# Extra Vector-engine waits in the Hyena convolution's forward quarter sums and inverse quarter outputs

A Trainium2 kernel in raw Bass, reviewed for correctness before it was run.

## The reference

~~~python
import numpy as np
import jax
import jax.numpy as jnp
def _softmax(x, axis=-1):
    return jax.nn.softmax(x, axis=axis)
def _gelu(x):
    return jax.nn.gelu(x, approximate=True)
def _silu(x):
    return jax.nn.silu(x)
def _sigmoid(x):
    return jax.nn.sigmoid(x)
def _layernorm(x, axis=-1, eps=1e-05):
    m = jnp.mean(x, axis=axis, keepdims=True)
    v = jnp.var(x, axis=axis, keepdims=True)
    return (x - m) / jnp.sqrt(v + eps)
def _scatter_add(tgt, idx, src, axis=0):
    return tgt.at[idx].add(src)
def _segment_sum(src, seg, n):
    return jax.ops.segment_sum(src, seg, n)
kernel_name = 'mk_decoder_postln_d1_seqx_r4_fa65c1'
def setup_inputs(seed: int=0):
    np.random.seed(seed)
    _w = jnp.asarray
    def _rec_inputs():
        import jax
        import jax.numpy as jnp
        _rk = jax.random.key(seed)
        x = 7.22e-05 + 1 * jax.random.normal(jax.random.fold_in(_rk, 1), (4, 1024, 256), jnp.float32)
        _lenS = 1024 - jax.random.randint(jax.random.fold_in(_rk, 7), (4,), 0, max(1, 1024 // 4) + 1, jnp.int32)
        _lenS2 = 64 - jax.random.randint(jax.random.fold_in(_rk, 8), (4,), 0, max(1, 64 // 4) + 1, jnp.int32)
        _ctx_1024P = jax.random.normal(jax.random.fold_in(_rk, 11), (4, 16, 256), jnp.float32)
        _ctx_1024c = jax.random.dirichlet(jax.random.fold_in(_rk, 511), 0.3 * jnp.ones((16,), jnp.float32), (4, 64))
        _ctx_1024t = jnp.einsum('bsk,bkd->bsd', _ctx_1024c, _ctx_1024P)
        _ctx_1024t = _ctx_1024t * jax.lax.rsqrt(jnp.mean(jnp.square(_ctx_1024t)) + 1e-12) * 0.953939
        ctx_1024 = 4.13588e-05 + 0.999923 * (_ctx_1024t + 0.3 * jax.random.normal(jax.random.fold_in(_rk, 611), (4, 64, 256), jnp.float32))
        return (x, ctx_1024)
    x, ctx_1024 = _rec_inputs()
    def _L0_attn_setup():
        import jax, jax.numpy as jnp
        import numpy as np
        EMB_DIM = 33
        FREQ = 10.0
        ORDER = 2
        def _hyena_filter(L, D, w1, b1, w2, b2, filt_bias, filt_decay):
            t = jnp.linspace(0.0, 1.0, L)[:, None]
            bands = jnp.linspace(0.0, EMB_DIM - 1.0, EMB_DIM)[None, :]
            pe = jnp.sin(t * bands * FREQ)
            h = jnp.sin(FREQ * (pe @ w1.T + b1)) @ w2.T + b2
            h = h.reshape(L, ORDER, D).transpose(1, 2, 0)
            t_window = jnp.linspace(0.0, 1.0, L)[None, None, :]
            decay = jnp.exp(-jnp.exp(filt_decay)[..., None] * t_window)
            h = h * decay + filt_bias[..., None]
            return h * (1.0 / L)
        def _depthwise_conv3(x, w, b):
            xp = jnp.pad(x, ((0, 0), (0, 0), (1, 1)))
            return w[:, 0, None] * xp[:, :, :-2] + w[:, 1, None] * xp[:, :, 1:-1] + w[:, 2, None] * xp[:, :, 2:] + b[:, None]
        key = jax.random.key(seed)
        ks = jax.random.split(key, 8)
        B, L, D = (2, 1024, 256)
        OD = (ORDER + 1) * D
        std = 0.02
        return {'u': jax.random.normal(ks[0], (B, L, D), jnp.float32), 'w_in': jax.random.normal(ks[1], (OD, D), jnp.float32) * std, 'b_in': jnp.zeros((OD,), jnp.float32), 'conv_w': jax.random.normal(ks[2], (OD, 3), jnp.float32) * std, 'conv_b': jnp.zeros((OD,), jnp.float32), 'w1': jax.random.normal(ks[3], (64, EMB_DIM), jnp.float32) * std, 'b1': jnp.zeros((64,), jnp.float32), 'w2': jax.random.normal(ks[4], (ORDER * D, 64), jnp.float32) * std, 'b2': jnp.zeros((ORDER * D,), jnp.float32), 'filt_bias': jnp.zeros((ORDER, D), jnp.float32), 'filt_decay': jnp.ones((ORDER, D), jnp.float32) * -3.0, 'w_out': jax.random.normal(ks[5], (D, D), jnp.float32) * std, 'b_out': jnp.zeros((D,), jnp.float32)}
    _L0_attn_all = _L0_attn_setup()
    _L0_attn_in = {k: v for k, v in _L0_attn_all.items() if k in ('w_in', 'b_in', 'conv_w', 'conv_b', 'w1', 'b1', 'w2', 'b2', 'filt_bias', 'filt_decay', 'w_out', 'b_out')}
    del _L0_attn_all
    def _L0_xattn_setup():
        import jax, jax.numpy as jnp
        import numpy as np
        import math
        B, S, D, H = (4, 512, 256, 16)
        DH = D // H
        def _split_heads(x):
            b, s, _ = x.shape
            return x.reshape(b, s, H, DH).transpose(0, 2, 1, 3)
        key = jax.random.key(seed)
        ks = jax.random.split(key, 12)
        sc = 1.0 / math.sqrt(D)
        return {'x_q': jax.random.normal(ks[0], (B, S, D), jnp.float32), 'x_kv': jax.random.normal(ks[1], (B, S, D), jnp.float32), 'W_q': jax.random.normal(ks[2], (D, D), jnp.float32) * sc, 'b_q': jnp.zeros((D,), jnp.float32), 'W_k': jax.random.normal(ks[3], (D, D), jnp.float32) * sc, 'b_k': jnp.zeros((D,), jnp.float32), 'W_v': jax.random.normal(ks[4], (D, D), jnp.float32) * sc, 'b_v': jnp.zeros((D,), jnp.float32), 'W_out': jax.random.normal(ks[5], (D, D), jnp.float32) * sc, 'b_out': jnp.zeros((D,), jnp.float32)}
    _L0_xattn_all = _L0_xattn_setup()
    _L0_xattn_in = {k: v for k, v in _L0_xattn_all.items() if k in ('W_q', 'b_q', 'W_k', 'b_k', 'W_v', 'b_v', 'W_out', 'b_out')}
    del _L0_xattn_all
    def _L0_ffn_setup():
        import jax, jax.numpy as jnp
        import numpy as np
        HIDDEN = 256
        INNER = 1024
        def _weight_quant(w):
            scale = 1.0 / jnp.clip(jnp.mean(jnp.abs(w)), 1e-05)
            wq = jnp.clip(jnp.round(w * scale), -1.0, 1.0) / scale
            return w + jax.lax.stop_gradient(wq - w)
        def _act_quant(x):
            scale = 127.0 / jnp.clip(jnp.max(jnp.abs(x), axis=-1, keepdims=True), 1e-05)
            xq = jnp.clip(jnp.round(x * scale), -128.0, 127.0) / scale
            return x + jax.lax.stop_gradient(xq - x)
        def _bitlinear(x, w):
            return jnp.einsum('bsi,oi->bso', _act_quant(x), _weight_quant(w))
        key = jax.random.key(seed)
        k0, k1, k2, k3 = jax.random.split(key, 4)
        x = jax.random.normal(k0, (4, 512, HIDDEN), dtype=jnp.float32)
        w_gate = jax.random.normal(k1, (INNER, HIDDEN), dtype=jnp.float32) / np.sqrt(HIDDEN)
        w_up = jax.random.normal(k2, (INNER, HIDDEN), dtype=jnp.float32) / np.sqrt(HIDDEN)
        w_down = jax.random.normal(k3, (HIDDEN, INNER), dtype=jnp.float32) / np.sqrt(INNER)
        return {'x': x, 'w_gate': w_gate, 'w_up': w_up, 'w_down': w_down}
    _L0_ffn_all = _L0_ffn_setup()
    _L0_ffn_in = {k: v for k, v in _L0_ffn_all.items() if k in ('w_gate', 'w_up', 'w_down')}
    del _L0_ffn_all
    return {'x': x, 'ctx_1024': ctx_1024, 'L0_attn_w_in': _L0_attn_in['w_in'], 'L0_attn_b_in': _L0_attn_in['b_in'], 'L0_attn_conv_w': _L0_attn_in['conv_w'], 'L0_attn_conv_b': _L0_attn_in['conv_b'], 'L0_attn_w1': _L0_attn_in['w1'], 'L0_attn_b1': _L0_attn_in['b1'], 'L0_attn_w2': _L0_attn_in['w2'], 'L0_attn_b2': _L0_attn_in['b2'], 'L0_attn_filt_bias': _L0_attn_in['filt_bias'], 'L0_attn_filt_decay': _L0_attn_in['filt_decay'], 'L0_attn_w_out': _L0_attn_in['w_out'], 'L0_attn_b_out': _L0_attn_in['b_out'], 'L0_xattn_W_q': _L0_xattn_in['W_q'], 'L0_xattn_b_q': _L0_xattn_in['b_q'], 'L0_xattn_W_k': _L0_xattn_in['W_k'], 'L0_xattn_b_k': _L0_xattn_in['b_k'], 'L0_xattn_W_v': _L0_xattn_in['W_v'], 'L0_xattn_b_v': _L0_xattn_in['b_v'], 'L0_xattn_W_out': _L0_xattn_in['W_out'], 'L0_xattn_b_out': _L0_xattn_in['b_out'], 'L0_ffn_w_gate': _L0_ffn_in['w_gate'], 'L0_ffn_w_up': _L0_ffn_in['w_up'], 'L0_ffn_w_down': _L0_ffn_in['w_down']}
def reference(x, ctx_1024, L0_attn_w_in, L0_attn_b_in, L0_attn_conv_w, L0_attn_conv_b, L0_attn_w1, L0_attn_b1, L0_attn_w2, L0_attn_b2, L0_attn_filt_bias, L0_attn_filt_decay, L0_attn_w_out, L0_attn_b_out, L0_xattn_W_q, L0_xattn_b_q, L0_xattn_W_k, L0_xattn_b_k, L0_xattn_W_v, L0_xattn_b_v, L0_xattn_W_out, L0_xattn_b_out, L0_ffn_w_gate, L0_ffn_w_up, L0_ffn_w_down):
    import jax
    import jax.numpy as jnp
    def _L0_attn_ref(u, w_in, b_in, conv_w, conv_b, w1, b1, w2, b2, filt_bias, filt_decay, w_out, b_out):
        import jax, jax.numpy as jnp
        import numpy as np
        EMB_DIM = 33
        FREQ = 10.0
        ORDER = 2
        def _hyena_filter(L, D, w1, b1, w2, b2, filt_bias, filt_decay):
            t = jnp.linspace(0.0, 1.0, L)[:, None]
            bands = jnp.linspace(0.0, EMB_DIM - 1.0, EMB_DIM)[None, :]
            pe = jnp.sin(t * bands * FREQ)
            h = jnp.sin(FREQ * (pe @ w1.T + b1)) @ w2.T + b2
            h = h.reshape(L, ORDER, D).transpose(1, 2, 0)
            t_window = jnp.linspace(0.0, 1.0, L)[None, None, :]
            decay = jnp.exp(-jnp.exp(filt_decay)[..., None] * t_window)
            h = h * decay + filt_bias[..., None]
            return h * (1.0 / L)
        def _depthwise_conv3(x, w, b):
            xp = jnp.pad(x, ((0, 0), (0, 0), (1, 1)))
            return w[:, 0, None] * xp[:, :, :-2] + w[:, 1, None] * xp[:, :, 1:-1] + w[:, 2, None] * xp[:, :, 2:] + b[:, None]
        B, L, D = u.shape
        res = u @ w_in.T + b_in
        res = res.transpose(0, 2, 1)
        res = _depthwise_conv3(res, conv_w, conv_b)
        res = res.reshape(B, ORDER + 1, D, L)
        x = res[:, :-1]
        v = res[:, -1]
        h = _hyena_filter(L, D, w1, b1, w2, b2, filt_bias, filt_decay)
        n_fft = 2 * L
        for n in range(ORDER):
            v_fft = jnp.fft.rfft(v, n=n_fft, axis=-1)
            h_fft = jnp.fft.rfft(h[n], n=n_fft, axis=-1)
            y = jnp.fft.irfft(v_fft * h_fft, n=n_fft, axis=-1)[..., :L]
            v = y * x[:, n]
        return v.transpose(0, 2, 1) @ w_out.T + b_out
    def _L0_xattn_ref(x_q, x_kv, W_q, b_q, W_k, b_k, W_v, b_v, W_out, b_out):
        import jax, jax.numpy as jnp
        import numpy as np
        import math
        B, S, D, H = (4, 512, 256, 16)
        DH = D // H
        def _split_heads(x):
            b, s, _ = x.shape
            return x.reshape(b, s, H, DH).transpose(0, 2, 1, 3)
        q = x_q @ W_q.T + b_q
        k = x_kv @ W_k.T + b_k
        v = x_kv @ W_v.T + b_v
        qh, kh, vh = (_split_heads(q), _split_heads(k), _split_heads(v))
        scale = 1.0 / math.sqrt(DH)
        scores = jnp.einsum('bhqd,bhkd->bhqk', qh, kh) * scale
        attn = jax.nn.softmax(scores, axis=-1)
        ctx = jnp.einsum('bhqk,bhkd->bhqd', attn, vh)
        ctx = ctx.transpose(0, 2, 1, 3).reshape(x_q.shape[0], x_q.shape[1], D)
        return ctx @ W_out.T + b_out
    def _L0_ffn_ref(x, w_gate, w_up, w_down):
        import jax, jax.numpy as jnp
        import numpy as np
        HIDDEN = 256
        INNER = 1024
        def _weight_quant(w):
            scale = 1.0 / jnp.clip(jnp.mean(jnp.abs(w)), 1e-05)
            wq = jnp.clip(jnp.round(w * scale), -1.0, 1.0) / scale
            return w + jax.lax.stop_gradient(wq - w)
        def _act_quant(x):
            scale = 127.0 / jnp.clip(jnp.max(jnp.abs(x), axis=-1, keepdims=True), 1e-05)
            xq = jnp.clip(jnp.round(x * scale), -128.0, 127.0) / scale
            return x + jax.lax.stop_gradient(xq - x)
        def _bitlinear(x, w):
            return jnp.einsum('bsi,oi->bso', _act_quant(x), _weight_quant(w))
        gate = jax.nn.silu(_bitlinear(x, w_gate))
        up = _bitlinear(x, w_up)
        return _bitlinear(gate * up, w_down)
    x = _layernorm(x + _L0_attn_ref(x, L0_attn_w_in, L0_attn_b_in, L0_attn_conv_w, L0_attn_conv_b, L0_attn_w1, L0_attn_b1, L0_attn_w2, L0_attn_b2, L0_attn_filt_bias, L0_attn_filt_decay, L0_attn_w_out, L0_attn_b_out), axis=-1)
    x = _layernorm(x + _L0_xattn_ref(x, ctx_1024, L0_xattn_W_q, L0_xattn_b_q, L0_xattn_W_k, L0_xattn_b_k, L0_xattn_W_v, L0_xattn_b_v, L0_xattn_W_out, L0_xattn_b_out), axis=-1)
    x = _layernorm(x + _L0_ffn_ref(x, L0_ffn_w_gate, L0_ffn_w_up, L0_ffn_w_down), axis=-1)
    return x
_drawn_inputs = setup_inputs
def setup_inputs(seed=0):
    import zlib
    import numpy as np
    out = dict(_drawn_inputs(seed))
    spreads = {'L0_attn_b_in': (0.0, 0.8),
     'L0_attn_conv_b': (0.0, 0.8),
     'L0_attn_b1': (0.0, 0.8),
     'L0_attn_b2': (0.0, 0.8),
     'L0_attn_filt_bias': (0.0, 0.8),
     'L0_attn_filt_decay': (-3.0, 0.6),
     'L0_attn_b_out': (0.0, 0.1),
     'L0_xattn_b_q': (0.0, 0.379),
     'L0_xattn_b_k': (0.0, 0.8),
     'L0_xattn_b_v': (0.0, 0.1),
     'L0_xattn_b_out': (0.0, 0.1)}
    factors = {'L0_attn_w_in': 8.0,
     'L0_attn_conv_w': 8.0,
     'L0_attn_w1': 8.0,
     'L0_attn_w2': 8.0,
     'L0_attn_w_out': 8.0}
    for name, (base, spread) in spreads.items():
        noise = np.random.default_rng([zlib.crc32(name.encode()), seed]).standard_normal(out[name].shape)
        drawn = base * np.exp(spread * noise) if base else spread * noise
        out[name] = jnp.asarray(drawn.astype(out[name].dtype))
    for name, factor in factors.items():
        out[name] = (out[name] * factor).astype(out[name].dtype)
    return out
~~~

## The kernel before

This version failed with a data race:

~~~text
RaceCondition: Single-core race (core 0)
WRITE(sums_c) without proper synchronization with prior op READ(sums_c) which is DVE instruction #34, but this WRITE is only synchronized with DVE instructions through #31.
Prior Instruction I-1911 : DVE TensorScalarPtr out=[dt.float32@z_cplx_set+512:[[3072, 128], [1, 512]]] in=[dt.float32@turned_c_set:[[1024, 128], [1, 512]], -0.7071067690849304, dt.float32@sums_c_set:[[2048, 128], [512, 2], [1, 256]]] op0=AluOpType.mult reverse0=False op1=AluOpType.add reverse1=False apply_transpose=False is_tensor_scalar_addr=False is_scalar_tensor_tensor=True is_tensor_tensor_scan=False negate_second_output=False  update:S[z_ready]++1
Current Instruction I-1915 : DVE TensorScalarPtr out=[dt.float32@sums_c_set:[[2048, 128], [1, 512]]] in=[dt.float32@sums_c_set+512:[[2048, 128], [1, 512]], -0.7071067690849304, dt.float32@spec_y_set:[[4096, 128], [512, 2], [1, 256]]] op0=AluOpType.mult reverse0=False op1=AluOpType.add reverse1=False apply_transpose=False is_tensor_scalar_addr=False is_scalar_tensor_tensor=True is_tensor_tensor_scan=False negate_second_output=False  update:S[vec_seq]++1
~~~

Parts that the change does not touch are left out, as marked.

~~~python
from contextlib import ExitStack
import numpy as np
import concourse.bass as bass
from concourse import mybir
F32 = mybir.dt.float32
BF16 = mybir.dt.bfloat16
I16 = mybir.dt.int16
ALU = mybir.AluOpType
ACT = mybir.ActivationFunctionType
AX_X = mybir.AxisListType.X
B, L, D = 4, 1024, 256
NTOK = B * L
NCTX = 64
HEADS, DH = 16, 16
INNER = 1024
ORDER = 2
EMB = 33
HID = 64
P = 128
DT = D // P
LN_EPS = 1e-5
FREQ = 10.0
N = 2 * L
Q = L // 4
MT = Q // P
ROOT_HALF = float(np.float32(np.sqrt(0.5)))
# ... lines 27 to 29 left out
BANKS = 8
J_RES0, J_RES4 = 2, 3
COMPLEX_STEPS = {0: 2, 2: 1, 3: 5}
F_C0, F_SN0, F_S0, F_CN0, F_C4, F_S4 = 0, 2, 4, 6, 8, 10
F_COMPLEX = {2: 12, 1: 18, 5: 24}
F_BLOCKS = 30
I_COMPLEX = {2: 0, 1: 4 * 2 * P, 5: 8 * 2 * P}
I_RES0, I_RES4 = 12 * 2 * P, 12 * 2 * P + 2 * Q
I_COLS = 12 * 2 * P + 4 * Q
MAGIC = 12582912.0
TWO_PI_HI = 6.28125
TWO_PI_MID = float(np.float32(2 * np.pi - 6.28125))
TWO_PI_LO = float(np.float32(2 * np.pi - 6.28125 - float(np.float32(2 * np.pi - 6.28125))))
PI_CLAMP = 3.1415925
G_OUT = 4
# ... lines 45 to 93 left out
class Ticks:
    def __init__(self, per_step, before=0):
        self.per_step, self.before, self.k, self.step = per_step, before, 0, 0
    def tick(self):
        self.k += 1
        return self.now()
    def now(self):
        return self.before + self.per_step * self.step + self.k
    def begin(self, step):
        self.step, self.k = step, 0
def hyena(nc, d, x1_dram):
    with ExitStack() as ctx:
        def sb(name, shape, dt=F32):
            return ctx.enter_context(nc.sbuf_tensor(name, shape, dt))
        def sem(name):
            return ctx.enter_context(nc.semaphore(name))
# ... lines 110 to 154 left out
        PS = [ctx.enter_context(nc.psum_tensor(f"bank{i}", [P, 512], F32)) for i in range(8)]
        FB, IB = PS[0:4], PS[4:8]
        I_2, I_0, I_1, I_5 = range(4)
        QUARTERS = (0, 2, 1, 3)
# ... lines 159 to 163 left out
        decay_ready = sem("decay_ready"); h_mm = sem("h_mm"); h_used = sem("h_used")
        z_ready = sem("z_ready"); fwd_done = sem("fwd_done"); h_evac = sem("h_evac")
        prod_done = sem("prod_done"); y_ready = sem("y_ready"); inv_done = sem("inv_done")
        i_evac = sem("i_evac"); yb_used = sem("yb_used")
        gated = sem("gated")
        tr_done = sem("tr_done"); xq_evac = sem("xq_evac")
        proj_done = sem("proj_done"); res_evac = sem("res_evac"); mid_tap = sem("mid_tap")
        conv_done = sem("conv_done"); out_mm = sem("out_mm"); out_used = sem("out_used"); biased = sem("biased")
        var_ready = sem("var_ready"); rstd_ready = sem("rstd_ready"); x1_ready = sem("x1_ready")
        TILES = (4, 5, 0, 1, 2, 3)
        GROUPS = L // P // G_OUT
# ... lines 175 to 216 left out
        def _(pe):
# ... lines 218 to 239 left out
            def fwd(u):
                for q in range(4):
                    pe.wait_ge(z_ready, 4 * (u + ORDER) + q + 1)
                    if q >= 2:
                        pe.wait_ge(prod_done, 8 * u + 2 * (q - 2) + 2)
# ... lines 245 to 310 left out
            for n in range(ORDER):
                for q in range(4):
                    pe.wait_ge(z_ready, 4 * n + q + 1)
                    if n == 0 and q == 0:
                        pe.wait_ge(h_used, L // P)
# ... lines 316 to 328 left out
            def batch(b, last_one, first):
# ... lines 330 to 332 left out
                if not last_one:
                    pe.wait_ge(ld_xt, 16 * (b + 2))
                    pe.wait_ge(prod_done, 8 * (u + 1))
                    if not first:
                        pe.wait_ge(out_used, 4 * b)
                    project(b + 1, 0, 4)
                    pe.wait_ge(res_evac, 12 * (b + 1) + 4)
                pe.wait_ge(gated, 2 * (u + 1))
                if last_one:
                    pe.wait_ge(prod_done, 8 * (u + 1))
                    pe.wait_ge(out_used, 4 * b)
                turn(x0_t)
                if not last_one:
                    pe.wait_ge(i_evac, 4 * (2 * u + 2))
                    project(b + 1, 4, 12)
                fwd(u + 1)
                if not last_one:
                    pe.wait_ge(res_evac, 12 * (b + 2))
                inv(u + 1, 0)
                if not last_one:
                    pe.wait_ge(conv_done, 6 * (b + 1) + 2)
                    pe.wait_ge(prod_done, 8 * (u + 2))
                    turn(v_t)
                inv(u + 1, 1)
                if not last_one:
                    fwd(u + 2)
                    pe.wait_ge(prod_done, 8 * (u + 3))
                pe.wait_ge(gated, 2 * (u + 2))
                out_project(b)
            batch(0, False, True)
            with pe.Fori(1, B - 1) as b:
                batch(b, False, False)
            batch(B - 1, True, False)
        @block.scalar
        def _(act):
            fn = nc.scalar.activation
            seq = Ticks(0)
            act.wait_ge(ld_filter, 16 * 8)
            fn(decay_rate, decay_rate, ACT.Exp).then_inc(act_seq, 1)
            act.wait_ge(sin_arg, 1)
            fn(hid[0:HID, :], arg, ACT.Sin).then_inc(hid_ready, 1)
            act.wait_ge(act_seq, 1)
            for i in range(L // P):
                if i >= 2:
                    act.wait_ge(h_used, i - 1)
                fn(decay[:, i % 2, :], decay_rate, ACT.Exp, scale=neg_t[:, i:i + 1]).then_inc(decay_ready, 1)
            for n in range(ORDER):
                for q in range(4):
                    act.wait_ge(fwd_done, 4 * n + q + 1)
                    if q == 1:
                        fn(spec_h0[:, n, :], IB[0][:, :], ACT.Copy)
                    for k in range(2):
                        last = fn(spec_h[:, n, 2 * q + k, :], FB[2 * (q % 2) + k][:, :], ACT.Copy)
                    last.then_inc(h_evac, 1)
            def evac_rows(b, t_from, t_to, first=False):
                for t in range(t_from, t_to):
                    if not (first and t < 2):
                        act.wait_ge(conv_done, 6 * b + t - 1)
                    for c in range(2):
                        act.wait_ge(proj_done, 12 * b + 2 * t + c + 1)
                        fn(res[:, t % 2, 1 + c * 512:1 + (c + 1) * 512], proj_bank(2 * t + c)[:, :], ACT.Identity,
                           bias=b_in[:, TILES[t]:TILES[t] + 1]).then_inc(res_evac, 1)
                    act.wait_ge(res_evac, 12 * b + 2 * t + 2)
                    dst = (v_t[:, t, :] if t < 2 else x0_t[:, t - 2, :] if t < 4
                           else x1_t[:, b % 2, t - 4, :])
                    fn(dst, res[:, t % 2, 1:L + 1], ACT.Identity, bias=conv_b[:, TILES[t]:TILES[t] + 1],
                       scale=conv_w[:, TILES[t], 1:2]).then_inc(mid_tap, 1)
            def evac_turn(u):
                for n, a in enumerate(QUARTERS):
                    act.wait_ge(tr_done, 4 * u + n + 1)
                    fn(xq[:, a, :, :], FB[a][:, :].rearrange("p (m d) -> p m d", m=MT), ACT.Copy)\
                        .then_inc(xq_evac, 1)
            def evac_inverse(u, h, first=False):
                i = 2 * u + h
                if not first:
                    act.wait_ge(yb_used, i)
                for bank in (I_2, I_0, I_1, I_5):
                    act.wait_ge(inv_done, 4 * i + bank + 1)
                    last = fn(yb[:, bank, :], IB[bank][:, :], ACT.Copy)
                    if bank != I_0:
                        n, factor = {I_2: (0, ROOT_HALF), I_1: (1, COS_8), I_5: (2, COS_8)}[bank]
                        last = fn(yc[:, n, :], IB[bank][:, 2 * P:4 * P], ACT.Copy, scale=factor)
                    last.then_inc(i_evac, 1)
            act.wait_ge(ld_main, 16 * 7)
            act.wait_ge(consts_set, 2)
            act.wait_ge(z_ready, 4 * ORDER)
            evac_rows(0, 0, 6, first=True)
            evac_turn(0)
            def batch(b, last_one, first):
                u = 2 * b
                evac_inverse(u, 0, first)
                evac_inverse(u, 1)
                if not last_one:
                    if not first:
                        act.wait_ge(out_mm, 4 * b)
                    evac_rows(b + 1, 0, 2)
                act.wait_ge(z_ready, 4 * (u + ORDER) + 4)
                evac_turn(u + 1)
                if not last_one:
                    act.wait_ge(tr_done, 4 * (u + 2))
                    evac_rows(b + 1, 2, 6)
                evac_inverse(u + 1, 0)
                if not last_one:
                    act.wait_ge(z_ready, 4 * (u + 1 + ORDER) + 4)
                    evac_turn(u + 2)
                evac_inverse(u + 1, 1)
            batch(0, False, True)
            with act.Fori(1, B - 1) as b:
                batch(b, False, False)
            batch(B - 1, True, False)
        @block.gpsimd
        def _(pool):
            nc.gpsimd.memset(res[:], 0.0).then_inc(consts_set, 1)
            nc.gpsimd.memset(half_neg[:], -0.5).then_inc(consts_set, 1)
            def add_products(u, first=False):
                for j in range(BANKS):
                    pool.wait_ge(prod_done, 8 * u + j + 1)
                    if j == 0 and not first:
                        pool.wait_ge(inv_done, 8 * u)
                    s = 2 * (j % 2)
                    nc.gpsimd.tensor_tensor(spec_y[:, j, 0:D], prod[:, s, 0:D], prod[:, s + 1, D:2 * D], ALU.subtract)
                    nc.gpsimd.tensor_tensor(spec_y[:, j, D:2 * D], prod[:, s + 1, 0:D], prod[:, s, D:2 * D], ALU.add)\
                        .then_inc(y_ready, 1)
            def rstd_groups(b):
                for g in range(GROUPS):
                    pool.wait_ge(ld_xtok, 16 * (GROUPS * b + g + 1))
                    nc.gpsimd.tensor_tensor(x_tok[:], x_tok[:], b_out[:].unsqueeze(1).broadcast_to([P, G_OUT, D]),
                                            ALU.add).then_inc(biased, 1)
                    pool.wait_ge(var_ready, GROUPS * b + g + 1)
                    nc.gpsimd.tensor_tensor(rstd[:, :], rstd[:, :], half_neg[:, :], ALU.pow).then_inc(rstd_ready, 1)
            pool.wait_ge(z_ready, 4 * ORDER)
            pool.wait_ge(consts_set, 2)
            add_products(0, first=True)
            def batch(b, last_one):
                add_products(2 * b + 1)
                if not last_one:
                    add_products(2 * b + 2)
                rstd_groups(b)
            with pool.Fori(0, B - 1) as b:
                batch(b, False)
            batch(B - 1, True)
        @block.vector
        def _(dve):
            tt = nc.vector.tensor_tensor
            ts = nc.vector.tensor_scalar
            stt = nc.vector.scalar_tensor_tensor
            seq = Ticks(0)
            nc.vector.memset(hid[HID:HID + 1, :], 1.0).then_inc(hid_ready, 1)
            dve.wait_ge(ld_filter, 16 * 8)
            dve.wait_ge(hid_mm, 1)
            for c in range(2):
                ts(arg[:, c * 512:(c + 1) * 512], IB[c][0:HID, :], b1[:, 0:1], FREQ, ALU.add, ALU.mult)\
                    .then_inc(vec_seq, 1)
                seq.tick()
            dve.wait_ge(vec_seq, seq.now())
            ts(turns, arg, 1.0 / (2 * np.pi), MAGIC, ALU.mult, ALU.add).then_inc(vec_seq, 1)
            dve.wait_ge(vec_seq, seq.tick())
            ts(turns, turns, MAGIC, None, ALU.subtract).then_inc(vec_seq, 1)
            dve.wait_ge(vec_seq, seq.tick())
            for part in (TWO_PI_HI, TWO_PI_MID, TWO_PI_LO):
                stt(arg, turns, -part, arg, ALU.mult, ALU.add).then_inc(vec_seq, 1)
                dve.wait_ge(vec_seq, seq.tick())
            ts(arg, arg, PI_CLAMP, -PI_CLAMP, ALU.min, ALU.max).then_inc(sin_arg, 1)
            for i in range(L // P):
                dve.wait_ge(h_mm, i + 1)
                dve.wait_ge(decay_ready, i + 1)
                tt(h_time[:, i, :], FB[i % 4][:, :], decay[:, i % 2, :], ALU.mult).then_inc(h_used, 1)
                dve.wait_ge(h_used, i + 1)
                tt(h_time[:, i, :], h_time[:, i, :], filt_bias, ALU.add).then_inc(vec_seq, 1)
                seq.tick()
            dve.wait_ge(vec_seq, seq.now())
            def quarter_sums(x0, x1, x2, x3, s, n_seq, evacuated=None):
                r2, r5, r1 = sums_c[:, 0], sums_c[:, 0], sums_c[:, 1]
                hi = 1
                def signal(instr):
                    instr.then_inc(vec_seq, 1)
                    n_seq.tick()
                def split(g, slot, src, factor):
                    for odd, sign in enumerate((1, -1)):
                        last = stt(z_cplx[:, g, odd], turned_c[:, slot], sign * factor, src[:, :, 0, :], ALU.mult, ALU.add)
                    last.then_inc(z_ready, 1)
                if evacuated is not None:
                    dve.wait_ge(xq_evac, evacuated + 2)
                signal(tt(r2[:, 0], x0, x2, ALU.subtract))
                signal(tt(z[:, Z0], x0, x2, ALU.add))
                if evacuated is not None:
                    dve.wait_ge(xq_evac, evacuated + 4)
                signal(tt(r2[:, 1], x1, x3, ALU.subtract))
                signal(tt(s13[:], x1, x3, ALU.add))
                dve.wait_ge(vec_seq, n_seq.now() - 1)
                signal(tt(turned_c[:, 0, 0], r2[:, 0, hi], r2[:, 1, hi], ALU.subtract))
                signal(tt(turned_c[:, 0, 1], r2[:, 0, hi], r2[:, 1, hi], ALU.add))
                dve.wait_ge(vec_seq, n_seq.now() - 2)
                signal(tt(z[:, Z4], z[:, Z0], s13[:], ALU.subtract))
                dve.wait_ge(vec_seq, n_seq.now() - 1)
                split(0, 0, r2, ROOT_HALF)
                tt(z[:, Z0], z[:, Z0], s13[:], ALU.add).then_inc(z_ready, 1)
                signal(stt(r1[:, 0], r2[:, 1], ROOT_HALF, x0, ALU.mult, ALU.add))
                signal(stt(r1[:, 1], s13[:], ROOT_HALF, x2, ALU.mult, ALU.add))
                signal(stt(r5[:, 0], r2[:, 1], -ROOT_HALF, x0, ALU.mult, ALU.add))
                dve.wait_ge(vec_seq, n_seq.now() - 1)
                signal(stt(turned_c[:, 1, 0], r1[:, 1, hi], -TAN_8, r1[:, 0, hi], ALU.mult, ALU.add))
                signal(stt(turned_c[:, 1, 1], r1[:, 0, hi], TAN_8, r1[:, 1, hi], ALU.mult, ALU.add))
                signal(stt(r5[:, 1], s13[:], -ROOT_HALF, x2, ALU.mult, ALU.add))
                dve.wait_ge(vec_seq, n_seq.now() - 1)
                split(1, 1, r1, COS_8)
                dve.wait_ge(vec_seq, n_seq.now())
                signal(stt(turned_c[:, 0, 0], r5[:, 0, hi], -TAN_8, r5[:, 1, hi], ALU.mult, ALU.subtract))
                signal(stt(turned_c[:, 0, 1], r5[:, 1, hi], -TAN_8, r5[:, 0, hi], ALU.mult, ALU.add))
                dve.wait_ge(vec_seq, n_seq.now())
                split(2, 0, r5, COS_8)
            for n in range(ORDER):
                if n:
                    dve.wait_ge(fwd_done, 4 * n)
                quarter_sums(*(h_time[:, 2 * a:2 * a + 2, n * D:(n + 1) * D] for a in range(4)), n, seq)
            def turned_sums(u):
                dve.wait_ge(fwd_done, 4 * (u + ORDER))
                quarter_sums(xq[:, 0], xq[:, 1], xq[:, 2], xq[:, 3], u + ORDER, seq, evacuated=4 * u)
            def products(u, n, first=False):
                for j in range(BANKS):
                    q = j // 2
                    if j % 2 == 0:
                        dve.wait_ge(fwd_done, 4 * (u + ORDER) + q + 1)
                    if not (first and j < 2):
                        dve.wait_ge(y_ready, 8 * u + j - 1)
                    s = 2 * (j % 2)
                    spectrum = FB[j % 4][:, :].rearrange("p (c d) -> p c d", c=2)
                    re = (spec_h0[:, n, :].rearrange("p (c d) -> p c d", c=2) if j == J_RES0
                          else spec_h[:, n, j, 0:D].unsqueeze(1).broadcast_to([P, 2, D]))
                    im = spec_h[:, n, j, D:2 * D].unsqueeze(1).broadcast_to([P, 2, D])
                    tt(prod[:, s, :].rearrange("p (c d) -> p c d", c=2), spectrum, re, ALU.mult)
                    tt(prod[:, s + 1, :].rearrange("p (c d) -> p c d", c=2), spectrum, im, ALU.mult)\
                        .then_inc(prod_done, 1)
            def quarters_out(u, h, gate, dst, turned=None):
                i = 2 * u + h
                even = lambda n: yb[:, n, 0:2 * P].rearrange("p (c n) -> p c n", c=2)
                odd = lambda n: yb[:, n, 2 * P:4 * P].rearrange("p (c n) -> p c n", c=2)
                split_c = lambda n: yc[:, n, :].rearrange("p (c n) -> p c n", c=2)
                def signal(instr):
                    instr.then_inc(vec_seq, 1)
                    seq.tick()
                dve.wait_ge(i_evac, 4 * i + 1)
                signal(stt(diff[:, 0], even(I_2), ROOT_HALF, split_c(0), ALU.mult, ALU.subtract))
                signal(tt(rot[:, 0, :, 0, :], even(I_2), odd(I_2), ALU.add))
                dve.wait_ge(i_evac, 4 * i + 2)
                signal(tt(ef[:, 0, :], yb[:, I_0, 0:Q], yb[:, I_0, Q:2 * Q], ALU.add))
                dve.wait_ge(vec_seq, seq.now() - 2)
                signal(tt(rot[:, 0, 0, 1, :], diff[:, 0, 0], diff[:, 0, 1], ALU.subtract))
                signal(tt(rot[:, 0, 1, 1, :], diff[:, 0, 0], diff[:, 0, 1], ALU.add))
                signal(tt(ef[:, 1, :], yb[:, I_0, 0:Q], yb[:, I_0, Q:2 * Q], ALU.subtract))
                for g, bank in ((1, I_1), (2, I_5)):
                    dve.wait_ge(i_evac, 4 * i + bank + 1)
                    signal(stt(diff[:, g], even(bank), COS_8, split_c(g), ALU.mult, ALU.subtract))
                    last = tt(rot[:, g, :, 0, :], even(bank), odd(bank), ALU.add)
                    if g == 1:
                        signal(last)
                last.then_inc(yb_used, 1)
                dve.wait_ge(y_ready, 8 * (u + 1))
                dve.wait_ge(vec_seq, seq.now() - 2)
                signal(stt(rot[:, 1, 0, 1, :], diff[:, 1, 1], -TAN_8, diff[:, 1, 0], ALU.mult, ALU.add))
                signal(stt(rot[:, 1, 1, 1, :], diff[:, 1, 0], TAN_8, diff[:, 1, 1], ALU.mult, ALU.add))
                dve.wait_ge(vec_seq, seq.now() - 2)
                signal(stt(rot[:, 2, 0, 1, :], diff[:, 2, 0], -TAN_8, diff[:, 2, 1], ALU.mult, ALU.subtract))
                signal(stt(rot[:, 2, 1, 1, :], diff[:, 2, 1], -TAN_8, diff[:, 2, 0], ALU.mult, ALU.add))
                efv, p_, m_, gs, gd = s13[:].rearrange("p a m -> p (a m)"), prod[:, 0], prod[:, 1], prod[:, 2], prod[:, 3]
                y2, y1, y5 = (rot[:, g].rearrange("p c m n -> p (c m n)") for g in range(3))
                signal(tt(gs, efv, y2, ALU.add))
                dve.wait_ge(vec_seq, seq.now() - 1)
                dve.wait_ge(yb_used, i + 1)
                signal(tt(m_, y1, y5, ALU.subtract))
                signal(tt(p_, y1, y5, ALU.add))
                signal(tt(gd, efv, y2, ALU.subtract))
                dve.wait_ge(vec_seq, seq.now())
                tt(ef[:, 0, :], prod[:, 1, 0:Q], prod[:, 1, Q:2 * Q], ALU.subtract).then_inc(vec_seq, 1); seq.tick()
                tt(ef[:, 1, :], prod[:, 1, 0:Q], prod[:, 1, Q:2 * Q], ALU.add).then_inc(vec_seq, 1); seq.tick()
                tt(yq[:, 0, :], prod[:, 2, 0:Q], prod[:, 0, 0:Q], ALU.add).then_inc(vec_seq, 1); seq.tick()
                tt(yq[:, 2, :], prod[:, 3, 0:Q], prod[:, 0, Q:2 * Q], ALU.subtract).then_inc(vec_seq, 1); seq.tick()
                dve.wait_ge(vec_seq, seq.now() - 2)
                stt(yq[:, 1, :], ef[:, 0, :], ROOT_HALF, prod[:, 3, Q:2 * Q], ALU.mult, ALU.add).then_inc(vec_seq, 1)
                seq.tick()
                stt(yq[:, 3, :], ef[:, 1, :], -ROOT_HALF, prod[:, 2, Q:2 * Q], ALU.mult, ALU.add).then_inc(vec_seq, 1)
                dve.wait_ge(vec_seq, seq.tick())
                if turned is not None:
                    dve.wait_ge(tr_done, turned)
                tt(dst, yq[:].rearrange("p a m -> p (a m)"), gate, ALU.mult).then_inc(gated, 1)
            def convolve(b, t_from, t_to):
                for t in range(t_from, t_to):
                    dst = (v_t[:, t, :] if t < 2 else x0_t[:, t - 2, :] if t < 4 else x1_t[:, b % 2, t - 4, :])
                    w = TILES[t]
                    dve.wait_ge(mid_tap, 6 * b + t + 1)
                    stt(dst, res[:, t % 2, 0:L], conv_w[:, w, 0:1], dst, ALU.mult, ALU.add).then_inc(vec_seq, 1)
                    dve.wait_ge(vec_seq, seq.tick())
                    stt(dst, res[:, t % 2, 2:L + 2], conv_w[:, w, 2:3], dst, ALU.mult, ALU.add).then_inc(conv_done, 1)
            def norm_out(b):
                for g in range(GROUPS):
                    i = GROUPS * b + g
                    dve.wait_ge(biased, i + 1)
                    for k in range(G_OUT // 2):
                        n = G_OUT // 2 * g + k
                        dve.wait_ge(out_mm, 4 * b + n + 1)
                        rows = x_tok[:, 2 * k:2 * k + 2, :]
                        tt(rows, FB[n][:, :].rearrange("p (t d) -> p t d", t=2), rows, ALU.add).then_inc(out_used, 1)
                        dve.wait_ge(out_used, 4 * b + n + 1)
                        for t in range(2 * k, 2 * k + 2):
                            nc.vector.bn_stats(stats[:, t, :], x_tok[:, t, :]).then_inc(vec_seq, 1); seq.tick()
                    dve.wait_ge(vec_seq, seq.now())
                    tt(mom[:, 0], stats[:, :, 1], stats[:, :, 4], ALU.add).then_inc(vec_seq, 1); seq.tick()
                    tt(mom[:, 1], stats[:, :, 1], stats[:, :, 4], ALU.subtract).then_inc(vec_seq, 1); seq.tick()
                    tt(mom[:, 2], stats[:, :, 2], stats[:, :, 5], ALU.add).then_inc(vec_seq, 1); seq.tick()
                    dve.wait_ge(vec_seq, seq.now())
                    ts(mean[:], mom[:, 0], 0.5, None, ALU.mult).then_inc(vec_seq, 1); seq.tick()
                    tt(mom[:, 1], mom[:, 1], mom[:, 1], ALU.mult).then_inc(vec_seq, 1); seq.tick()
                    ts(mom[:, 2], mom[:, 2], 1.0 / D, LN_EPS, ALU.mult, ALU.add).then_inc(vec_seq, 1); seq.tick()
                    dve.wait_ge(vec_seq, seq.now())
                    stt(rstd[:], mom[:, 1], 0.25, mom[:, 2], ALU.mult, ALU.add).then_inc(var_ready, 1)
                    dve.wait_ge(rstd_ready, i + 1)
                    for t in range(G_OUT):
                        last = ts(x_tok[:, t, :], x_tok[:, t, :], mean[:, t:t + 1], rstd[:, t:t + 1],
                                  ALU.subtract, ALU.mult)
                    last.then_inc(x1_ready, 1)
            dve.wait_ge(ld_main, 16 * 7)
            dve.wait_ge(consts_set, 2)
            convolve(0, 0, 6)
            turned_sums(0)
            products(0, 0, first=True)
            def batch(b, last_one):
                u = 2 * b
                gate1 = x1_t[:, b % 2, :, :]
                dve.wait_ge(conv_done, 6 * (b + 1))
                for h in range(2):
                    quarters_out(u, h, x0_t[:, h, :], x0_t[:, h, :])
                if not last_one:
                    convolve(b + 1, 0, 2)
                turned_sums(u + 1)
                if not last_one:
                    convolve(b + 1, 2, 6)
                products(u + 1, 1)
                quarters_out(u + 1, 0, gate1[:, 0, :], v_t[:, 0, :], None if last_one else 4 * (u + 3))
                if not last_one:
                    turned_sums(u + 2)
                quarters_out(u + 1, 1, gate1[:, 1, :], v_t[:, 1, :])
                if not last_one:
                    products(u + 2, 0)
                norm_out(b)
            before = seq.now()
            with dve.Fori(0, B - 1) as b:
                seq.before, seq.per_step = before, PER_BATCH
                seq.begin(b)
                batch(b, False)
                assert seq.k == PER_BATCH, seq.k
            seq.begin(B - 1)
            batch(B - 1, True)
PER_BATCH = 148
TILES_ALL = NTOK // P
CH = 4
CHUNKS = TILES_ALL // CH
CHUNKS_B = L // P // CH
HALF = INNER // 2
PAIRS = HEADS // 2
HEADS_T = P // DH
PV_W = 2 * DH + 2
FT = INNER // P
QMAX = 127.0
CLIP = 1e-5
def attention(nc, d, x1_dram, x2, w_gate, w_up, w_down, w_mean):
    with ExitStack() as ctx:
        def sb(name, shape, dt=F32):
            return ctx.enter_context(nc.sbuf_tensor(name, shape, dt))
        def sem(name):
            return ctx.enter_context(nc.semaphore(name))
        def psum(name, cols):
            return ctx.enter_context(nc.psum_tensor(name, [P, cols], F32))
        SET_UP = 3
        ident = sb("a_ident", [P, P])
        ones = sb("a_ones", [P, P])
        zeros = sb("a_zeros", [P, B * PAIRS * PV_W])
        head_mask = sb("head_mask", [P, HEADS_T, NCTX])
        ctx_t = sb("ctx_t", [P, DT, B, NCTX])
        ctx_2 = sb("ctx_2", [P, DT, B, 2, NCTX])
        wq = sb("wq", [P, DT, D]); wk = sb("wk", [P, DT, D]); wv = sb("wv", [P, DT, D]); wo = sb("wo", [P, DT, D])
        bq = sb("bq", [P, DT]); bk = sb("bk", [P, DT]); bv = sb("bv", [1, D]); bo = sb("bo", [P, D])
        k_t = sb("k_t", [P, DT, B, NCTX])
        k_blocks = sb("k_blocks", [P, B, DT, HEADS_T, NCTX])
        v_blocks = sb("v_blocks", [P, B, PAIRS, PV_W])
        w_raw = sb("w_raw", [P, 3, DT * INNER])
        w_abs = sb("w_abs", [P, DT * INNER]); w_sum = sb("w_sum", [P, 3]); w_scale = sb("w_scale", [P, 3])
        xa = sb("xa", [P, CH, D])
        x_t = sb("xa_t", [P, DT, CH * P])
        q_t = sb("q_t", [P, DT, CH * P])
        peak = sb("peak", [P, 2, HEADS])
        prob = sb("prob", [P, 2, HEADS * NCTX])
        prob_t = sb("prob_t", [P, HEADS * NCTX])
        inv_sum = sb("inv_sum", [P, 2, PAIRS, 2])
        ctx_tok = sb("ctx_tok", [P, 2, D])
        c_t = sb("c_t", [P, DT, P])
        stats = sb("a_stats", [P, CH, 6]); mom = sb("a_mom", [P, 3, CH]); mean = sb("a_mean", [P, CH])
        rstd = sb("a_rstd", [P, CH]); half_neg = sb("a_half_neg", [P, CH])
        ps_score = psum("ps_score", 1024)
        ps_a = [psum("ps_a0", 512), psum("ps_a1", 512)]
        ps_pt = psum("ps_pt", 1024)
        ps_pv = psum("ps_pv", 512)
        ps_wo = psum("ps_wo", 512)
        ld_kv = sem("ld_kv"); ld_x2 = sem("ld_x2"); ld_x2_first = sem("ld_x2_first"); ld_w = sem("ld_w"); ld_xa = sem("ld_xa")
        set_up = sem("a_set_up"); v_zero = sem("v_zero")
        k_mm = sem("k_mm"); k_evac = sem("k_evac"); k_ready = sem("k_ready")
        v_mm = sem("v_mm"); v_ready = sem("v_ready")
        w_sums = sem("w_sums"); w_total = sem("w_total"); w_scaled = sem("w_scaled"); w_seq = sem("w_seq"); w_floor = sem("w_floor")
        tr_x = sem("tr_x"); xt_evac = sem("xt_evac"); q_mm = sem("q_mm"); q_evac = sem("q_evac")
        s_mm = sem("s_mm"); peaked = sem("peaked"); shifted = sem("shifted"); exp_done = sem("exp_done")
        pt_mm = sem("pt_mm"); pt_evac = sem("pt_evac"); pv_mm = sem("pv_mm"); summed = sem("summed")
        normed = sem("normed"); ct_mm = sem("ct_mm"); ct_evac = sem("ct_evac"); wo_mm = sem("wo_mm")
        added = sem("added"); stat = sem("a_stat"); biased = sem("a_biased"); var_ready = sem("a_var"); rstd_ready = sem("a_rstd_s")
        aggregated = sem("a_aggr"); x2_ready = sem("x2_ready")
        block = ctx.enter_context(nc.Block())
        @block.sync
        def _(sp):
            ctx_src = d["ctx_t"].rearrange("(t p) (b n) -> p t b n", p=P, n=NCTX)
            loads = [(ctx_t[:, t], ctx_src[:, t]) for t in range(DT)]
            loads += [(ctx_2[:, t, :, r], ctx_src[:, t]) for t in range(DT) for r in range(2)]
            loads += [(w[:], d[n].rearrange("(t p) n -> p t n", p=P))
                      for w, n in ((wk, "wk_t"), (wv, "wv_t"), (wq, "wq_t"), (wo, "wo_t"))]
            loads += [(ident[:], d["c_ident"]), (head_mask[:], d["c_headmask"].rearrange("p (h n) -> p h n", n=NCTX)),
                      (bq[:], d["bq"]), (bk[:], d["bk"]), (bv[:], d["bv"]), (bo[:], d["bo"].broadcast_to([P, D]))]
            assert len(loads) == KV_LOADS
            for dst, src in loads:
                sp.dma_start(dst, src).then_inc(ld_kv, 16)
            def load_xa(c):
                if not (isinstance(c, int) and c == 0):
                    sp.wait_ge(tr_x, DT * c)
                rows = bass.ds(c * CH * P, CH * P)
                sp.dma_start(xa[:], x1_dram[rows, :].rearrange("(t p) n -> p t n", p=P)).then_inc(ld_xa, 16)
            load_xa(0)
            for c in range(CHUNKS):
                sp.dma_start(x2[:, c * CH:(c + 1) * CH, :],
                             x1_dram[c * CH * P:(c + 1) * CH * P, :].rearrange("(t p) n -> p t n", p=P))\
                    .then_inc(ld_x2 if c else ld_x2_first, 16)
            for i, (n, rows) in enumerate((("w_gate_t", DT), ("w_up_t", DT), ("w_down_t", FT))):
                sp.dma_start(w_raw[:, i, :].rearrange("p (t n) -> p t n", t=rows),
                             d[n].rearrange("(t p) n -> p t n", p=P)).then_inc(ld_w, 16)
            with sp.Fori(1, CHUNKS) as c:
                load_xa(c)
        @block.tensor
        def _(pe):
            mm, transpose = nc.tensor.matmul, nc.tensor.transpose
            pe.wait_ge(ld_kv, 16 * KV_LOADS)
            pe.wait_ge(set_up, SET_UP)
            for t in range(DT):
                for k in range(DT):
                    last = mm(ps_a[t][:, 0:B * NCTX], wk[:, k, t * P:(t + 1) * P],
                              ctx_t[:, k].rearrange("p b n -> p (b n)"), start=(k == 0), stop=(k == DT - 1))
            last.then_inc(k_mm, 1)
            for b in range(B):
                out = ps_score[:, b * D:(b + 1) * D]
                for k in range(DT):
                    mm(out, ctx_2[:, k, b].rearrange("p r n -> p (r n)"), wv[:, k, :], start=(k == 0), stop=False)
                last = mm(out, ones[0:1, :], bv[:, :], start=False, stop=True)
            last.then_inc(v_mm, 1)
            pe.wait_ge(k_evac, DT)
            def turn_x(c, t):
                if t == 0:
                    pe.wait_ge(ld_xa, 16 * (c + 1))
                    if not (isinstance(c, int) and c == 0):
# ... lines 795 to 1074 left out
KV_LOADS = 6 + 4 + 6
def feed_forward(nc, d, x2, w_gate, w_up, w_down, w_mean, out):
    with ExitStack() as ctx:
        def sb(name, shape, dt=F32):
            return ctx.enter_context(nc.sbuf_tensor(name, shape, dt))
        def sem(name):
            return ctx.enter_context(nc.semaphore(name))
        def psum(name, cols, dt=F32):
            return ctx.enter_context(nc.psum_tensor(name, [P, cols], dt))
        SET_UP = 2
# ... lines 1085 to 1110 left out
        LAST = TILES_ALL - 1
# ... lines 1112 to 1327 left out
def program(nc, d, out):
    x1_dram = nc.dram_tensor("x1_scratch", [NTOK, D], F32).ap()
    hyena(nc, d, x1_dram)
    with ExitStack() as ctx:
        def sb(name, shape, dt=F32):
            return ctx.enter_context(nc.sbuf_tensor(name, shape, dt))
# ... lines 1334 to 1358 left out
def kernel(**inputs):
# ... lines 1360 to 1364 left out
    for name, a in {**laid, **shape_constants()}.items():
        a = np.ascontiguousarray(a)
        arrays[f"in_{name}"] = a
        d[name] = nc.dram_tensor(f"in_{name}", list(a.shape), mybir.dt.from_np(a.dtype), kind="ExternalInput").ap()
    out = nc.dram_tensor("out_0", [NTOK, D], F32, kind="ExternalOutput").ap()
# ... lines 1370 to 1373 left out
~~~

## The change

The Hyena stage reuses a few scratch tensors on the Vector engine: `sums_c` holds first `r2` and then `r5`, and slot 0 of `turned_c` serves two splits. The change orders each reuse behind the instructions that still use the old contents, through the existing counters `vec_seq`, `z_ready` and `gated`. `quarter_sums` also ends with a wait for its last split, so whatever follows may take the scratch. Arithmetic, tick counts and the other engines stay as they were.

~~~diff
--- before.py
+++ after.py
@@ -525,23 +525,27 @@
                 dve.wait_ge(vec_seq, n_seq.now() - 2)
                 signal(tt(z[:, Z4], z[:, Z0], s13[:], ALU.subtract))
                 dve.wait_ge(vec_seq, n_seq.now() - 1)
                 split(0, 0, r2, ROOT_HALF)
+                dve.wait_ge(vec_seq, n_seq.now())
                 tt(z[:, Z0], z[:, Z0], s13[:], ALU.add).then_inc(z_ready, 1)
                 signal(stt(r1[:, 0], r2[:, 1], ROOT_HALF, x0, ALU.mult, ALU.add))
                 signal(stt(r1[:, 1], s13[:], ROOT_HALF, x2, ALU.mult, ALU.add))
+                dve.wait_ge(z_ready, 4 * s + 1)
                 signal(stt(r5[:, 0], r2[:, 1], -ROOT_HALF, x0, ALU.mult, ALU.add))
                 dve.wait_ge(vec_seq, n_seq.now() - 1)
                 signal(stt(turned_c[:, 1, 0], r1[:, 1, hi], -TAN_8, r1[:, 0, hi], ALU.mult, ALU.add))
                 signal(stt(turned_c[:, 1, 1], r1[:, 0, hi], TAN_8, r1[:, 1, hi], ALU.mult, ALU.add))
+                dve.wait_ge(vec_seq, n_seq.now() - 2)
                 signal(stt(r5[:, 1], s13[:], -ROOT_HALF, x2, ALU.mult, ALU.add))
                 dve.wait_ge(vec_seq, n_seq.now() - 1)
                 split(1, 1, r1, COS_8)
                 dve.wait_ge(vec_seq, n_seq.now())
                 signal(stt(turned_c[:, 0, 0], r5[:, 0, hi], -TAN_8, r5[:, 1, hi], ALU.mult, ALU.subtract))
                 signal(stt(turned_c[:, 0, 1], r5[:, 1, hi], -TAN_8, r5[:, 0, hi], ALU.mult, ALU.add))
                 dve.wait_ge(vec_seq, n_seq.now())
                 split(2, 0, r5, COS_8)
+                dve.wait_ge(z_ready, 4 * s + 4)
             for n in range(ORDER):
                 if n:
                     dve.wait_ge(fwd_done, 4 * n)
                 quarter_sums(*(h_time[:, 2 * a:2 * a + 2, n * D:(n + 1) * D] for a in range(4)), n, seq)
@@ -595,8 +599,10 @@
                 signal(stt(rot[:, 2, 0, 1, :], diff[:, 2, 0], -TAN_8, diff[:, 2, 1], ALU.mult, ALU.subtract))
                 signal(stt(rot[:, 2, 1, 1, :], diff[:, 2, 1], -TAN_8, diff[:, 2, 0], ALU.mult, ALU.add))
                 efv, p_, m_, gs, gd = s13[:].rearrange("p a m -> p (a m)"), prod[:, 0], prod[:, 1], prod[:, 2], prod[:, 3]
                 y2, y1, y5 = (rot[:, g].rearrange("p c m n -> p (c m n)") for g in range(3))
+                if h:
+                    dve.wait_ge(gated, i)
                 signal(tt(gs, efv, y2, ALU.add))
                 dve.wait_ge(vec_seq, seq.now() - 1)
                 dve.wait_ge(yb_used, i + 1)
                 signal(tt(m_, y1, y5, ALU.subtract))
~~~

## The check

The check is the build for the chip, then a run in the instruction-level simulator with its race detector on. The run must end, and the outputs must be finite and agree with the reference within bounds. The ways it can end:

A. it passes
B. a data race: two accesses to the same memory (SBUF, PSUM or DRAM) that nothing orders, a PSUM bank conflict among them
C. a semaphore race: a wait that different increments can meet, or an increment or clear that is not ordered with a wait and can change what the wait sees
D. deadlock or hang: instructions wait on each other for ever, whether the build finds the cycle, the simulator stops, or the run times out
E. NaN or inf turns up in an output or on the way
F. wrong values: finite, but they differ from the reference by more than the check allows
G. a read of memory that was never written or still holds another tile's data, or an access out of bounds
H. the build refuses the kernel: no space, an operand or instruction that the hardware rules do not allow, or a check of the builder such as low-precision accumulation
I. the chip stops the program with an error

## The review, before the run

The old report sets the rule: a Vector write after an earlier Vector read needs a semaphore, and a wait covers every Vector instruction up to the one that signalled.

**`quarter_sums`, numbered as in the report (first call is #26 to #47).**
- #26 to #29 write `r2[:,0]`, `Z0`, `r2[:,1]` and `s13`.
- #30 and #31 (`turned_c` slot 0) wait through #28, and #32 (`Z4`) waits through #29. Their sources are covered.
- `split(0, 0, r2, ...)` is #33 and #34, waited through #31.
- #35 rewrites `Z0`, which #32 reads. The new `dve.wait_ge(vec_seq, n_seq.now())` reaches #32.
- #36 and #37 write `sums_c[:, 1]`, which is disjoint from `r2`.
- #38 writes `r5[:, 0]` over `r2[:, 0]`, last read by #34. `z_ready` at `4 * s + 1` is exactly #34's increment. This was the reported race, and it is closed.
- #39 and #40 need `r1` (#36, #37). `now() - 1` is #37.
- #41 writes `r5[:, 1]` over `r2[:, 1]`, read by #36 and #38. The new `now() - 2` is #38.
- `split(1, 1, r1, ...)` waits through #40. #44 and #45 rewrite slot 0 of `turned_c` after a wait through #41, past its readers #33 and #34. The last split waits through #45.
- The closing wait `4 * s + 4` is #47, so a following call, or `quarters_out` on shared storage, starts clean. This matters for `ef`, which is `s13`.

**Counts.** `z_ready` rises four times per call. `s` is 0 and 1 for the filter and `u + ORDER` afterwards, matching the number of earlier calls. For `h` = 1, `gated` has reached `2u + 1 = i`. Each new wait names a Vector increment already issued, so none can deadlock. Only the Vector engine raises these counters, in order.

**Ticks.** Two `quarter_sums` give 30, four `quarters_out` give 92, six `convolve` steps give 6 and `norm_out` gives 20. The total is 148 = `PER_BATCH`. Waits add none.

**`quarters_out`.**
- `rot[:, 0, ., 1]` needs `diff[:, 0]`; the wait reaches that instruction.
- Groups 1 and 2 likewise reach their own `diff`.
- `gs` finds `ef` and `rot[:, 0]` finished.
- `m_` and `p_` follow `yb_used` and `now() - 1`.
- `ef` is rewritten only after `gd`.
- `yq` is rewritten after the previous gate product.
- `prod` becomes scratch only after `y_ready` reaches `8 * (u + 1)`.

**Other engines.**
- `xq` is rewritten after `z_ready` reaches `4 * (u + ORDER) + 4`.
- `z` is rewritten after `fwd_done`.
- `spec_y` is rewritten after `inv_done`.
- `v_t` is gated after `tr_done`, or in the last batch after the previous `norm_out` has seen `out_mm`.
- `x1_t` alternates by `b % 2`, and `out_mm` protects the older half.
- The visible order of the four compute engines closes no cycle.

**Numerics.** Residues 0, 4, 2, 1 and 5 with their half-quarter rotations, and the inverse combinations, check algebraically. Nothing arithmetic changed.

**Least trust.** `quarters_out` deserves the least. The old run stopped before it, its waits are tight, and hidden allocations could alias. Writes such as `rot[:, 0, 0, 1, :]` interleave with an unfinished strided write to `rot[:, 0, :, 0, :]`. The bytes are disjoint, so this is safe if the detector compares actual elements and not bounding ranges. The omitted tensor-engine lines are a smaller risk.

Chances: A 75%, B 14%, C 2%, D 2%, E 1%, F 3%, G 1%, H 1%, I 1%.

Forecast: A

## The result

The version passed the check.

## Why

**The reported place.** From the first Vector `memset`, the code counts to #26 for the first instruction of the first `quarter_sums` call. #33 and #34 are `split(0, 0, r2, ROOT_HALF)`, and #38 writes `r5[:, 0]` over the `r2[:, 0]` that #34 reads. The old run stopped there, synchronized only through #31. That matches `dve.wait_ge(vec_seq, n_seq.now() - 1)` before the split, which leaves out #32 and all that follows.

The new line before #38 is `dve.wait_ge(z_ready, 4 * s + 1)`. Each call raises `z_ready` four times: at #34, #35, #43 and #47. So `4 * s + 1` is #34's own increment, and #34 precedes the wait in code order. `4 * s + 3` would have named #43, which lies behind the wait, and the engine would have hung. Passing `u` in place of `u + ORDER` would have named a count already reached, ordering nothing.

**The other half of `r5`.** #41 writes `r5[:, 1]` over `r2[:, 1]`, which #38 reads. The wait before #39 reaches only #37. The new `dve.wait_ge(vec_seq, n_seq.now() - 2)` stands after the ticks of #38, #39 and #40, so it reaches #38. With `- 3` it would have stopped at #37 and left the reported pattern one step further on.

**Slot 0 of `turned_c`.** #44 and #45 rewrite what #33 and #34 read. The unchanged `dve.wait_ge(vec_seq, n_seq.now())` before #44 reaches #41, which comes after both readers.

**`Z0`.** #35 rewrites `z[:, Z0]`, which #32 reads. The new `dve.wait_ge(vec_seq, n_seq.now())` reaches #32. The old run had no such wait, yet its report names #38 and not #35. So the runs do not show that this wait was needed.

**The closing wait and `gated`.** `dve.wait_ge(z_ready, 4 * s + 4)` reaches #47. Between successive calls the waits on `fwd_done` already come after the tensor engine's waits on `z_ready`. In `quarters_out`, `dve.wait_ge(gated, i)` for `h` = 1 asks for `2u + 1`. That is the count after the `h` = 0 gate product, already issued. Earlier `vec_seq` waits in that same call already reach instructions after that product. Both lines are safe. A run without either of them: not run.

**Counts and values.** The change adds waits and no increments. The ticks per batch remain 30 + 92 + 6 + 20 = 148, as `assert seq.k == PER_BATCH, seq.k` demands. No operand or arithmetic instruction changed.

**What decides and what stays open.** The old report and the pass establish that the five waits together suffice for this check, and that the run ends with values in bounds. They do not say which of the waits besides the one before #38 were needed. Storage that shares memory through lines left out above could be why some are there. That the rest of the stage is ordered rests on the pass and on the visible lines.

## On a chip

No chip run is shown, so the pass leaves open whether these orderings and the numbers hold on silicon. The Trainium skill's page "VectorE: DVE Perf Modes" reports stale reads on trn2 when a Vector instruction reads what the one before it wrote and no semaphore lies between. The reported hazard was a write after a read by an earlier instruction, for which that page gives no measurement.

## The review in hindsight

The forecast was right. The step that decided it was numbering the instructions from the report and finding that "`z_ready` at `4 * s + 1` is exactly #34's increment", then showing that `now() - 2` is #38 for the second half of `r5`. The check that every new wait names an increment already issued ruled out a hang at these waits, and the tick count of 148 was correct.

Two reasons were looser than the code allows. "The old report sets the rule: a Vector write after an earlier Vector read needs a semaphore" says more than the report does. In the old version #35 overwrote `z[:, Z0]` after #32 read it, synchronized only through #31, and the report names #38 instead.

The closing wait was justified by "This matters for `ef`, which is `s13`". The last reader of `s13` in the call is #41, and the wait before #44 already reaches it. Neither slip touched the forecast, since both concern waits that do no harm.

## What to carry to other kernels

When scratch storage is reused under a second name, as `r5` takes over `r2` here, list every reader of the old contents, on every engine, and find the wait that reaches each of them. A wait on an older instruction of the same engine does not cover it: the report above shows one that stopped at #31 while the reader was #34. For each added wait on a counter that the same engine raises, check that the awaited increment precedes it in code order and is not a count passed long ago. A detector report names one pair, so check the neighbouring reuses by hand.
